# A change to a kernel

A Trainium2 kernel in Tile. Each change is traced through the code before it is run; then its result is given, and at the end why.

## The kernel

This version passes the check below.

~~~python
from contextlib import ExitStack
import numpy as np
import concourse.bass as bass
import concourse.tile as tile
from concourse import mybir
from concourse._compat import with_exitstack
F32 = mybir.dt.float32
F32R = mybir.dt.float32r
BF16 = mybir.dt.bfloat16
AF = mybir.ActivationFunctionType
ALU = mybir.AluOpType
AX = mybir.AxisListType
P = 128
D = 256
HID = 1024
NH = 16
CH = 512
NST = 10
NEG = -1.0e30
LEAD = 24
PMD = 2.0
PND = 2.5
LFRAC = 0.6
NK = 6
NXT = 5
LASTF = 0.0
AVH = 3
NS = 3
@with_exitstack
def kernel_body(
    ctx: ExitStack,
    tc: tile.TileContext,
    x: bass.AP,
    wexp: bass.AP,
    wcon: bass.AP,
    bfly: bass.AP,
    upb: bass.AP,
    brow: bass.AP,
    wproj: bass.AP,
    cmat: bass.AP,
    cmask: bass.AP,
    out: bass.AP,
):
    nc = tc.nc
    NCH = x.shape[0] // CH
    cpool = ctx.enter_context(tc.tile_pool(name="cpool", bufs=1))
    dpool = ctx.enter_context(tc.tile_pool(name="dpool", bufs=1, space=bass.MemoryType.DRAM))
    ps = ctx.enter_context(tc.tile_pool(name="ps", bufs=1, space=bass.MemoryType.PSUM))
    psav = ctx.enter_context(tc.tile_pool(name="psav", bufs=1, space=bass.MemoryType.PSUM))
    def bank(name, tag="x", dt=F32):
        return ps.tile([P, CH], dt, tag=tag, name=name, bufs={"x": 7 - NS, "s": NS}[tag])
    tables = {"cur": None, "last": {}, "n": 0}
    def after(ins, others, reason):
        for o in others:
            tc.add_manual_dep(
                ins.ins, o.ins.name, mybir.DependencyInfo(mybir.DependencyClass.NoSync, mybir.DependencyReason.DATA), reason=reason
            )
    def act(ins, table=None):
        if table is None:
            return ins
        if tables["cur"] != table:
            tables["prev"] = tables["last"].get(tables["cur"], [])[-24:]
            tables["last"][table] = []
            tables["cur"] = table
        after(ins, tables["prev"], "table")
        tables["last"][table].append(ins)
        return ins
    ident = cpool.tile([P, P], F32, tag="ident", name="ident")
    identb = cpool.tile([P, P], BF16, tag="identb", name="identb")
    mask = cpool.tile([P, CH], F32, tag="mask", name="mask")
    hb = cpool.tile([P, D], F32, tag="hb", name="hb")
    mhalf = cpool.tile([P, 4], F32, tag="mhalf", name="mhalf")
    ones = cpool.tile([3, 4, CH], BF16, tag="ones", name="ones")
    beff = cpool.tile([P, 8], F32, tag="beff", name="beff")
    wup_h = cpool.tile([P, 2, HID], F32R, tag="wup_h", name="wup_h")
    wup_l = cpool.tile([P, 2, HID], F32R, tag="wup_l", name="wup_l")
    wdn_h = cpool.tile([P, 8, D], F32R, tag="wdn_h", name="wdn_h")
    wdn_l = cpool.tile([P, 8, D], F32R, tag="wdn_l", name="wdn_l")
    wp_h = cpool.tile([P, 4, 2, D], F32R, tag="wp_h", name="wp_h")
    wp_l = cpool.tile([P, 4, 2, D], F32R, tag="wp_l", name="wp_l")
    avb = [psav.tile([P, CH], F32, tag=f"av{i}", name=f"av{i}") for i in range(1)]
    kd = [[dpool.tile([96, 8, CH], BF16, tag=f"kd{c}_{h}", name=f"kd{c}_{h}") for h in range(2)] for c in range(NCH)]
    qd = [[dpool.tile([96, 8, CH], BF16, tag=f"qd{c}_{h}", name=f"qd{c}_{h}") for h in range(2)] for c in range(NCH)]
    vd = [dpool.tile([P, 4, 4, 4, 17], F32, tag=f"vd{c}", name=f"vd{c}") for c in range(NCH)]
    w0 = ctx.enter_context(tc.tile_pool(name="w0", bufs=1))
    def xhatT(src, name):
        st = w0.tile([P, 4, 6], F32, tag="st", name=f"st{name}", bufs=2)
        mv = w0.tile([P, 4, 2], F32, tag="mv", name=f"mv{name}", bufs=2)
        ve = w0.tile([P, 4], F32, tag="ve", name=f"ve{name}", bufs=2)
        rs = w0.tile([P, 4], F32, tag="rs", name=f"rs{name}", bufs=2)
        xh = w0.tile([P, 4, D], F32, tag="xh", name=f"xh{name}", bufs=1)
        for t in range(4):
            nc.vector.bn_stats(st[:, t, :], src[:, t, :])
            nc.vector.bn_aggr(mv[:, t, :], st[:, t, :])
        nc.gpsimd.tensor_scalar(ve, mv[:, :, 1], 1e-5, None, op0=ALU.add)
        nc.gpsimd.tensor_tensor(rs, ve, mhalf, ALU.pow)
        yield 0.0, 3.4
        for t in range(4):
            nc.vector.tensor_scalar(
                xh[:, t, :], src[:, t, :], mv[:, t, 0:1], rs[:, t : t + 1], op0=ALU.subtract, op1=ALU.mult
            )
        yield 0.0, 1.6
        return (yield from transpose_split(xh, name))
    def transpose_split(src, name):
        th = w0.tile([P, 2, CH], F32R, tag="th", name=f"th{name}", bufs=2)
        tl = w0.tile([P, 2, CH], F32R, tag="tl", name=f"tl{name}", bufs=2)
        for kc in range(2):
            pp = bank(f"ptr{name}{kc}")
            for t in range(4):
                nc.tensor.transpose(pp[:, t * P : (t + 1) * P], src[:, t, kc * P : (kc + 1) * P], ident)
            act(nc.scalar.activation(th[:, kc, :], pp, AF.Identity))
            nc.vector.tensor_tensor(tl[:, kc, :], pp, th[:, kc, :].bitcast(F32), ALU.subtract)
            yield 0.45, 0.0
        yield 0.0, 1.5
        return th, tl
    def prod3(dst, lhs, rhs):
        n = 0
        for kc in range(2):
            for a, b in ((0, 0), (0, 1), (1, 0)):
                nc.tensor.matmul(dst, lhs[a](kc), rhs[b](kc), start=(n == 0), stop=(n == 5))
                n += 1
    def ffn(th, tl, dst, name):
        yb = [bank(f"yb{name}{i}") for i in range(2)]
        def down(m, gh, gl):
            for t in range(4):
                o = yb[t // 2][:, (t % 2) * D : (t % 2 + 1) * D]
                tk = slice(t * P, (t + 1) * P)
                for i, (g, w) in enumerate(((gh, wdn_h), (gh, wdn_l), (gl, wdn_h))):
                    nc.tensor.matmul(
                        o,
                        g[:, tk],
                        w[:, m, :],
                        start=(m == 0 and t % 2 == 0 and i == 0),
                        stop=(m == 7 and t % 2 == 1 and i == 2),
                        skip_group_check=True,
                    )
        pend = []
        for m in range(8):
            pu = bank(f"pu{name}{m}", "x")
            ms = slice(m * P, (m + 1) * P)
            prod3(
                pu,
                [lambda k: wup_h[:, k, ms], lambda k: wup_l[:, k, ms]],
                [lambda k: th[:, k, :], lambda k: tl[:, k, :]],
            )
            g32 = w0.tile([P, CH], F32, tag="g32", name=f"g32{name}{m}", bufs=2)
            gh = w0.tile([P, CH], F32R, tag="gh", name=f"gh{name}{m}", bufs=3)
            gl = w0.tile([P, CH], F32R, tag="gl", name=f"gl{name}{m}", bufs=3)
            act(nc.scalar.activation(gh, pu, AF.Gelu, bias=beff[:, m : m + 1]), "gelu")
            act(nc.scalar.activation(g32, pu, AF.Gelu, bias=beff[:, m : m + 1]), "gelu")
            nc.gpsimd.tensor_tensor(gl, g32, gh.bitcast(F32), ALU.subtract)
            pend.append((m, gh, gl))
            if m == 4:
                nc.gpsimd.tensor_tensor(dst, dst, hb.unsqueeze(1).broadcast_to([P, 4, D]), ALU.add)
            yield 1.3, 0.0
            if len(pend) == 3:
                down(*pend.pop(0))
                yield 1.3, 0.0
        for p in pend:
            down(*p)
            yield 1.3, 0.0
        for i in range(2):
            dv = dst[:, 2 * i : 2 * i + 2, :]
            nc.vector.tensor_tensor(dv, yb[i].rearrange("p (t d) -> p t d", t=2), dv, ALU.add)
        yield "done"
        yield 0.0, 1.0
    x1s = {}
    def part_a(c):
        n = f"a{c}"
        xt = w0.tile([P, 4, D], F32, tag="x", name=f"x{n}", bufs=NXT)
        nc.sync.dma_start(xt, x[c * CH : (c + 1) * CH, :].rearrange("(t p) d -> p t d", p=P))
        yield 0.0, 0.0
        th, tl = yield from xhatT(xt, n)
        yield "head"
        x1 = x1s[c] = xt
        yield from ffn(th, tl, x1, n)
        th, tl = yield from xhatT(x1, n + "b")
        xs = [lambda k: th[:, k, :], lambda k: tl[:, k, :]]
        for j in range(2):
            for half in range(2):
                pq = bank(f"pq{n}{j}{half}")
                hs = slice(half * P, (half + 1) * P)
                prod3(pq, [lambda k: wp_h[:, j, k, hs], lambda k: wp_l[:, j, k, hs]], xs)
                pt = w1.tile([P, 3, CH], BF16, tag="pt", name=f"pt{n}{j}{half}", bufs=2)
                r1 = w1.tile([P, CH], F32, tag="r1", name=f"r1{n}{j}{half}", bufs=2)
                act(nc.scalar.activation(pt[:, 0, :], pq, AF.Identity))
                nc.vector.tensor_tensor(r1, pq, pt[:, 0, :], ALU.subtract)
                act(nc.scalar.activation(pt[:, 1, :], r1, AF.Identity))
                nc.gpsimd.tensor_tensor(pt[:, 2, :], r1, pt[:, 1, :], ALU.subtract)
                d = (qd, kd)[j][c][half]
                dv = d[0:96].rearrange("(r k) h q -> (k h) r q", k=16)
                if j == 1:
                    nc.sync.dma_start(dv[:, 0:3, :], pt)
                    nc.sync.dma_start(dv[:, 3:5, :], pt[:, 0:2, :])
                    nc.sync.dma_start(dv[:, 5, :], pt[:, 0, :])
                else:
                    nc.sync.dma_start(dv[:, 0:3, :], pt[:, 0:1, :].broadcast_to([P, 3, CH]))
                    nc.sync.dma_start(dv[:, 3:5, :], pt[:, 1:2, :].broadcast_to([P, 2, CH]))
                    nc.sync.dma_start(dv[:, 5, :], pt[:, 2, :])
                yield 1.3, 0.3
        vs = w1.tile([P, 4, 4, 4, 17], F32, tag="vs", name=f"vs{n}", bufs=1)
        nc.gpsimd.memset(vs[:, :, :, :, 16], 1.0)
        for i in range(2):
            pv = bank(f"pv{n}{i}")
            for tt in range(2):
                t = 2 * i + tt
                tk = slice(t * P, (t + 1) * P)
                o = pv[:, tt * D : (tt + 1) * D]
                k = 0
                for kc in range(2):
                    for a, b in ((th, wp_h), (th, wp_l), (tl, wp_h)):
                        nc.tensor.matmul(
                            o, a[:, kc, tk], b[:, 2, kc, :], start=(tt == 0 and k == 0), stop=(tt == 1 and k == 5), skip_group_check=True
                        )
                        k += 1
                act(
                    nc.scalar.activation(
                        vs[:, :, t, :, 0:16], o.rearrange("p (g h v) -> p g h v", g=4, h=4), AF.Identity
                    )
                )
            yield 1.4, 0.3
        nc.sync.dma_start(vd[c], vs)
        yield 0.0, 0.0
    attns = {}
    def part_c(c):
        n = f"c{c}"
        th, tl = yield from transpose_split(attns.pop(c), n)
        x1 = x1s.pop(c)
        x2 = x1
        for i in range(2):
            po = bank(f"po{n}{i}")
            for tt in range(2):
                t = 2 * i + tt
                tk = slice(t * P, (t + 1) * P)
                o = po[:, tt * D : (tt + 1) * D]
                k = 0
                for kc in range(2):
                    for a, b in ((th, wp_h), (th, wp_l), (tl, wp_h)):
                        nc.tensor.matmul(
                            o, a[:, kc, tk], b[:, 3, kc, :], start=(tt == 0 and k == 0), stop=(tt == 1 and k == 5), skip_group_check=True
                        )
                        k += 1
            nc.vector.tensor_tensor(
                x2[:, 2 * i : 2 * i + 2, :], po.rearrange("p (t d) -> p t d", t=2), x1[:, 2 * i : 2 * i + 2, :], ALU.add
            )
            yield 1.4, 0.3
        th, tl = yield from xhatT(x2, n + "b")
        yield "head"
        yield from ffn(th, tl, x2, n)
        nc.sync.dma_start(out[c * CH : (c + 1) * CH, :].rearrange("(t p) d -> p t d", p=P), x2)
        yield 0.0, 0.0
    kring = []
    kpos = [0]
    qtiles = {}
    def load_k(c, g, kc, which):
        kt = kring[kpos[0] % NK]
        kpos[0] += 1
        h0 = (g % 2) * 4
        nc.sync.dma_start(kt[0:96], kd[kc][g // 2][:, h0 : h0 + 4, :])
        return kt
    def s_stream(c, g):
        qt = w1.tile([99, 4, CH], BF16, tag="qt", name=f"qt{c}_{g}", bufs=3)
        h0 = (g % 2) * 4
        nc.sync.dma_start(qt[0:96], qd[c][g // 2][:, h0 : h0 + 4, :])
        qtiles[c, g] = qt
        mx = w1.tile([P, 4, 4, NCH], F32, tag="mx", name=f"mx{c}_{g}", bufs=2)
        for kc in range(c + 1):
            kt = load_k(c, g, kc, "s")
            for t in range(4):
                for h in range(4):
                    sp = bank(f"s{c}_{g}_{kc}_{t}_{h}", "s")
                    w = CH if kc < c else (t + 1) * P
                    nc.tensor.matmul(sp[:, :w], qt[0:96, h, t * P : (t + 1) * P], kt[0:96, h, :w], start=True, stop=True)
                    if kc < c:
                        nc.vector.tensor_reduce(out=mx[:, t, h, kc : kc + 1], in_=sp, axis=AX.X, op=ALU.max)
                    else:
                        jk = w1.tile([P, CH], BF16, tag="jk", name="jk", bufs=3)
                        nc.vector.tensor_tensor_reduce(
                            out=jk[:, :w],
                            in0=sp[:, :w],
                            in1=mask[:, CH - w : CH],
                            scale=1.0,
                            scalar=NEG,
                            op0=ALU.add,
                            op1=ALU.max,
                            accum_out=mx[:, t, h, kc : kc + 1],
                        )
                    yield
        nm = w1.tile([P, 4, 4], F32, tag="nm", name=f"nm{c}_{g}", bufs=2)
        r1 = w1.tile([P, 4, 4], F32, tag="nr1", name=f"nr1{c}_{g}", bufs=2)
        mp = w1.tile([P, 4, 3, 4], BF16, tag="mp", name=f"mp{c}_{g}", bufs=2)
        if c == 0:
            nc.gpsimd.tensor_scalar(nm, mx[:, :, :, 0], -1.0, None, op0=ALU.mult)
        else:
            nc.vector.tensor_reduce(out=nm, in_=mx[:, :, :, : c + 1], axis=AX.X, op=ALU.max, negate=True)
        nc.gpsimd.tensor_copy(mp[:, :, 0, :], nm)
        nc.gpsimd.tensor_tensor(r1, nm, mp[:, :, 0, :], ALU.subtract)
        nc.gpsimd.tensor_copy(mp[:, :, 1, :], r1)
        nc.gpsimd.tensor_tensor(mp[:, :, 2, :], r1, mp[:, :, 1, :], ALU.subtract)
        def rows():
            pm = bank(f"pm{c}_{g}", "x", BF16)
            for t in range(4):
                nc.tensor.transpose(pm[:12, t * P : (t + 1) * P], mp[:, t].rearrange("p r h -> p (r h)"), identb)
            mt = w1.tile([12, CH], BF16, tag="mt", name=f"mt{c}_{g}", bufs=2)
            act(nc.scalar.activation(mt, pm[:12, :], AF.Identity))
            for r in range(3):
                nc.sync.dma_start(qt[96 + r : 97 + r, :, :], mt[4 * r : 4 * r + 4, :])
        defer(PMD, ("pm", c, g), rows)
        yield
    def st_stream(c, g):
        qt = qtiles.pop((c, g))
        av = avb[(4 * c + g) % len(avb)]
        nkb = 4 * (c + 1)
        kt = vt = None
        def avmm(kb, ptiles, vt):
            off = max(0, kb - 4 * c) * P
            for h in range(4):
                nc.tensor.matmul(
                    av[32 * h : 32 * h + 17, off:],
                    vt[:, kb % 4, h, :],
                    ptiles[h][:, : CH - off],
                    start=(kb == 0),
                    stop=(kb == nkb - 1),
                    tile_position=(0, 32 * h),
                    skip_group_check=True,
                )
        pend = None
        for kb in range(nkb):
            kc = kb // 4
            if kb % 4 == 0:
                kt = load_k(c, g, kc, "t")
                vt = w1.tile([P, 4, 4, 17], F32, tag="vt", name=f"vt{c}_{g}_{kc}", bufs=3)
                nc.sync.dma_start(vt, vd[kc][:, g])
            off = max(0, kb - 4 * c) * P
            w = CH - off
            pts = []
            for h in range(4):
                sp = bank(f"st{c}_{g}_{kb}_{h}", "x")
                nc.tensor.matmul(
                    sp[:, :w], kt[:, h, (kb % 4) * P : (kb % 4 + 1) * P], qt[:, h, off:], start=True, stop=True
                )
                pt = w1.tile([P, CH], F32, tag="p", name=f"p{c}_{g}_{kb}_{h}", bufs=8)
                act(nc.scalar.activation(pt[:, :w], sp[:, :w], AF.Exp, scale=0.25), "exp")
                if kb >= 4 * c:
                    nc.gpsimd.affine_select(pt[:, :P], pt[:, :P], [[1, P]], ALU.is_ge, 0.0, base=0, channel_multiplier=-1)
                pts.append(pt)
                if h == AVH and pend is not None:
                    yield 0.43
                    avmm(*pend)
                    yield 0.91
                elif h != 0 and h != 2:
                    yield 0.43
            pend = (kb, pts, vt)
        avmm(*pend)
        yield 0.91
        ev = w1.tile([P, CH], F32, tag="ev", name=f"ev{c}_{g}", bufs=2)
        act(nc.scalar.activation(ev, av, AF.Identity))
        def normalize():
            if g == 0:
                attns[c] = w1.tile([P, 4, D], F32, tag="attn", name=f"attn{c}", bufs=2)
            pn = bank(f"pn{c}_{g}")
            for t in range(4):
                nc.tensor.transpose(pn[:, t * P : (t + 1) * P], ev[:, t * P : (t + 1) * P], ident)
            pv = pn.rearrange("p (t h v) -> p t h v", t=4, h=4)
            rc = w1.tile([P, 4, 4], F32, tag="rc", name=f"rc{c}_{g}", bufs=2)
            nc.vector.reciprocal(rc, pv[:, :, :, 16])
            nc.vector.tensor_tensor(
                attns[c][:, :, g * 64 : (g + 1) * 64].rearrange("p t (h v) -> p t h v", h=4),
                pv[:, :, :, 0:16],
                rc.unsqueeze(3).broadcast_to([P, 4, 4, 16]),
                ALU.mult,
            )
        defer(PND, ("pn", c, g), normalize)
        yield 0.0
    now = [0.0]
    deferred = []
    def defer(delay, key, fn):
        deferred.append((now[0] + delay, key, fn))
    def flush(match=None):
        for d in list(deferred):
            if d[0] <= now[0] or (match is not None and match(d[1])):
                deferred.remove(d)
                d[2]()
    groups = [(c, g) for c in range(NCH) for g in range(4)]
    s_units = [16 * (c + 1) + 1 for c, _ in groups]
    def s_all():
        for c, g in groups:
            yield from s_stream(c, g)
    s_iter = s_all()
    s_done = 0
    def s_to(pos):
        nonlocal s_done
        while s_done < pos:
            if next(s_iter, "end") == "end":
                s_done = 1 << 30
            else:
                s_done += 1
    class Lane:
        def __init__(self, gen, start=None):
            self.gen, self.start = gen, start
            self.ready, self.state = 0.0, "new"
        def step(self):
            if self.state == "new":
                self.state = "head"
                if self.start:
                    self.start()
            elif self.state == "at_ffn":
                self.state = "ffn"
            try:
                k = next(self.gen)
            except StopIteration:
                self.state = "end"
                return
            if k == "head":
                self.state = "at_ffn"
            elif k == "done":
                self.state = "tail"
            else:
                now[0] += k[0]
                self.ready = now[0] + k[1]
    def drive(lanes, goal, tick=lambda: None):
        while not goal():
            busy = any(f.state == "ffn" for f in lanes)
            free = [f for f in lanes if f.state != "end" and not (f.state == "at_ffn" and busy)]
            ready = [f for f in free if f.ready <= now[0]]
            if not ready:
                now[0] = min(f.ready for f in free)
                continue
            heads = [f for f in ready if f.state in ("new", "head")]
            (heads or ready)[0].step()
            flush()
            tick()
    fa = [Lane(part_a(c)) for c in range(NCH)]
    fc = [
        Lane(part_c(c), lambda c=c: flush(lambda k: k[0] == "pn" and k[1] == c))
        for c in range(NCH)
    ]
    with tc.tile_pool(name="prep", bufs=1) as prep, tc.tile_pool(name="prep2", bufs=2) as prep2:
        sel = prep.tile([P, 7, 2, P], F32, tag="sel", name="sel")
        bf = prep.tile([P, 2, NST, 8, 2], F32, tag="bf", name="bf")
        we = prep.tile([P, 8, D + 1], F32, tag="we", name="we")
        wc = prep.tile([P, 8, D], F32, tag="wc", name="wc")
        ub = prep.tile([P, 8], F32, tag="ub", name="ub")
        wp = prep.tile([P, 4, 2, D], F32, tag="wp", name="wp")
        br = prep.tile([P, 2, D], F32, tag="br", name="br")
        nc.sync.dma_start(bf, bfly)
        nc.sync.dma_start(sel, cmat[:, P:].rearrange("p (t b q) -> p t b q", t=7, b=2))
        nc.sync.dma_start(wc, wcon)
        nc.sync.dma_start(we, wexp)
        nc.sync.dma_start(ident, cmat[:, :P])
        fa[0].step()
        nc.sync.dma_start(ub, upb)
        nc.sync.dma_start(br[:, 0, :], brow[0:1, :].broadcast_to([P, D]))
        nc.sync.dma_start(br[:, 1, :], brow[1:2, :].broadcast_to([P, D]))
        nc.sync.dma_start(wp, wproj)
        nc.sync.dma_start(mask, cmask)
        nc.gpsimd.memset(mhalf, -0.5)
        nc.gpsimd.memset(ones, 1.0)
        for a in avb:
            nc.vector.memset(a, 0.0)
        def chain(w, order):
            up = order[0] == 0
            cur = prep2.tile([P, 8, P], F32, tag=f"t{w}", name=f"t{w}_0")
            nc.vector.tensor_copy(cur[:, :, 0:2], bf[:, w, order[0], :, :])
            n = 2
            for t in order[1:]:
                new = prep2.tile([P, 8, P], F32, tag=f"t{w}", name=f"t{w}_{t}")
                for b in range(2):
                    pp = bank("pp", "sx"[w])
                    pv = pp[:, : 8 * n].rearrange("p (c j) -> p c j", c=8)
                    nc.tensor.matmul(pv, sel[:, t, b, :], cur[:, :, :n], start=True, stop=True)
                    o = new[:, :, b * n : (b + 1) * n] if up else new[:, :, b : b + 2 * n - 1 : 2]
                    nc.vector.tensor_tensor(o, pv, bf[:, w, t, :, b : b + 1].broadcast_to([P, 8, n]), ALU.mult)
                cur = new
                n *= 2
            return cur
        def cross(src, dst, n, w, t):
            s = 1 << (t - 7)
            for c in range(8):
                b = (c >> (t - 7)) & 1
                tmp = prep2.tile([P, D + 1], F32, tag=f"tb{w}", name="tb", bufs=4)
                nc.scalar.activation(tmp[:, :n], src[:, c, :n], AF.Copy, scale=bf[:, w, t, c, b : b + 1])
                nc.vector.scalar_tensor_tensor(
                    dst[:, c, :n], src[:, c ^ s, :n], bf[:, w, t, c, 1 - b : 2 - b], tmp[:, :n], op0=ALU.mult, op1=ALU.add
                )
        tup = chain(0, [6, 5, 4, 3, 2, 1, 0])
        tdn = chain(1, [0, 1, 2, 3, 4, 5, 6])
        u = prep.tile([P, 8, D + 1], F32, tag="u", name="u")
        for c in range(8):
            pp = bank("pu", "s")
            nc.tensor.matmul(pp[:, : D + 1], tup[:, c, :], we[:, c, :], start=True, stop=True)
            nc.scalar.activation(u[:, c, :], pp[:, : D + 1], AF.Identity)
        cross(u, we, D + 1, 0, 7)
        cross(we, u, D + 1, 0, 8)
        cross(u, we, D + 1, 0, 9)
        u = we
        nc.vector.tensor_tensor(beff, u[:, :, D], ub, ALU.add)
        for m4 in range(2):
            for kc in range(2):
                pp = bank("pt", "s")
                for j in range(4):
                    nc.tensor.transpose(pp[:, j * P : (j + 1) * P], u[:, 4 * m4 + j, kc * P : (kc + 1) * P], ident)
                sl = slice(m4 * CH, (m4 + 1) * CH)
                nc.scalar.activation(wup_h[:, kc, sl], pp, AF.Identity)
                nc.vector.tensor_tensor(wup_l[:, kc, sl], pp, wup_h[:, kc, sl].bitcast(F32), ALU.subtract)
        drive(fa[:1], lambda: fa[0].state == "at_ffn")
        v = prep.tile([P, 8, D], F32, tag="v", name="v")
        cross(wc, v, D, 1, 9)
        cross(v, wc, D, 1, 8)
        cross(wc, v, D, 1, 7)
        for c in range(8):
            pp = bank("pd", "s")
            nc.tensor.matmul(pp[:, :D], tdn[:, c, :], v[:, c, :D], start=True, stop=True)
            wt = prep2.tile([P, D], F32, tag="wt", name="wt")
            nc.scalar.activation(wt, pp[:, :D], AF.Copy, scale=0.5)
            nc.scalar.activation(wdn_h[:, c, :], pp[:, :D], AF.Copy, scale=0.5)
            nc.gpsimd.tensor_tensor(wdn_l[:, c, :], wt, wdn_h[:, c, :].bitcast(F32), ALU.subtract)
        hb2 = prep.tile([P, D], F32, tag="hb2", name="hb2")
        nc.vector.tensor_tensor(hb2, br[:, 0, :], br[:, 1, :], ALU.add)
        nc.vector.tensor_scalar_mul(hb, hb2, 0.5)
        nc.vector.tensor_copy(identb, ident)
        drive(fa[:2], lambda: fa[0].state in ("tail", "end"))
        for j in range(4):
            nc.scalar.activation(wp_h[:, j], wp[:, j], AF.Identity)
            nc.gpsimd.tensor_tensor(wp_l[:, j], wp[:, j], wp_h[:, j].bitcast(F32), ALU.subtract)
    w1 = ctx.enter_context(tc.tile_pool(name="w1", bufs=1))
    for i in range(NK):
        kt = w1.tile([99, 4, CH], BF16, tag=f"kt{i}", name=f"kt{i}")
        nc.sync.dma_start(kt[96:99], ones)
        kring.append(kt)
    if NCH > 1:
        drive(fa[:2], lambda: fa[0].state == "end" and fa[1].state in ("tail", "end"))
    else:
        drive(fa[:1], lambda: fa[0].state == "end")
    s_to(s_units[0])
    queue = []
    for c in range(NCH):
        queue.append([fa[1], fa[2]] if c == 0 and NCH > 2 else [fa[1]] if c == 0 and NCH > 1 else [])
        if c >= 1:
            queue[c].append(fc[c - 1])
            if c + 2 < NCH:
                queue[c].append(fa[c + 2])
    A_COST, C_COST = 36.0, 27.0
    s_start = 0
    pend = []
    for i, (c, g) in enumerate(groups):
        if g == 0:
            pend += queue[c]
            t_fill = sum(C_COST if f in fc else A_COST for f in pend) - (27.0 if c == 0 else 0.0)
            done = 0.0
            total = 4 * (4 * (c + 1) * 1.78)
            el = 0.0 if c + 1 < NCH else -total * LASTF
        if g == 2 and c + 1 < NCH:
            drive(pend, lambda: fa[c + 1].state == "end")
        s_start += s_units[i]
        nxt = s_units[i + 1] if i + 1 < len(groups) else 0
        s_to(s_start)
        flush(lambda k: k == ("pm", c, g))
        lead = min(LEAD, LFRAC * nxt)
        span = total / 4 + t_fill / 4
        eg = 0.0
        t0 = now[0]
        def s_adv():
            f = min(1.0, max((now[0] - t0) / span, eg / (total / 4)))
            s_to(s_start + nxt * f + lead)
        for cost in st_stream(c, g):
            now[0] += cost
            el += cost
            eg += cost
            flush()
            s_adv()
            while pend and done < t_fill * el / (total if el <= total else el):
                free = [f for f in pend if f.ready <= now[0] and f.state != "end"]
                if free and free[0] is not pend[0]:
                    free = [f for f in free if f.state in ("new", "head")]
                if not free:
                    break
                f = free[0]
                if f.state == "at_ffn" and len(pend) > 1 and pend[1].state in ("new", "head"):
                    if pend[1].ready <= now[0]:
                        f = pend[1]
                    else:
                        break
                t1 = now[0]
                f.step()
                done += now[0] - t1
                flush()
                s_adv()
                while f.state == "ffn":
                    t1 = now[0]
                    f.step()
                    done += now[0] - t1
                    flush()
                    s_adv()
                pend = [f for f in pend if f.state != "end"]
    flush(lambda k: True)
    drive(pend + [fc[NCH - 1]], lambda: fc[NCH - 1].state == "end")
def _layout(i):
    f = np.float32
    g = lambda n: np.asarray(i[n])
    x = g("L0_attn_x")[0]
    we = np.concatenate([g("L0_ffn_W_exp").T, g("L0_ffn_b_exp")[:, None]], 1).reshape(8, P, D + 1).transpose(1, 0, 2)
    wc = g("L0_ffn_W_con").reshape(8, P, D).transpose(1, 0, 2)
    def scal(w, transposed):
        i = np.arange(HID)
        o = np.empty((NST, HID, 2), w.dtype)
        for t in range(NST):
            s = 1 << t
            k = (i // (2 * s)) * s + i % s
            r = (i >> t) & 1
            for b in range(2):
                o[t, :, b] = w[t, k, b, r] if transposed(t) else w[t, k, r, b]
        return o.reshape(NST, 8, P, 2).transpose(2, 0, 1, 3)
    bfly = np.stack(
        [scal(g("L0_ffn_up_weights"), lambda t: t < 7), scal(g("L0_ffn_down_weights"), lambda t: t >= 7)], 1
    )
    upb = g("L0_ffn_up_bias").reshape(8, P).T
    brow = np.stack([g("L0_ffn_b_con"), g("L0_ffn_down_bias")])
    qk = lambda w: w.reshape(2, 8, 16, D).transpose(3, 0, 2, 1).reshape(D, D)
    wv = g("L0_attn_WV").reshape(D, D).T
    wo = g("L0_attn_WO").transpose(0, 2, 1).reshape(D, D)
    wproj = np.stack([qk(g("L0_attn_WQ")), qk(g("L0_attn_WK")), wv, wo]).reshape(4, 2, P, D).transpose(2, 0, 1, 3)
    eye = np.eye(P, dtype=f)
    i = np.arange(P)
    sel = [eye[:, (i & ~(1 << t)) | (b << t)] for t in range(7) for b in range(2)]
    cmat = np.concatenate([eye] + sel, 1)
    cmask = np.zeros((P, CH), f)
    cmask[:, CH - P :] = np.where(np.arange(P)[None, :] <= np.arange(P)[:, None], 0.0, NEG)
    r = dict(x=x, wexp=we, wcon=wc, bfly=bfly, upb=upb, brow=brow, wproj=wproj, cmat=cmat, cmask=cmask)
    return {k: np.ascontiguousarray(v) for k, v in r.items()}
def kernel(**inputs):
    import concourse.bacc as _bacc
    from concourse.bass_utils import run_bass_kernel_spmd as _run
    nc = _bacc.Bacc("TRN2", target_bir_lowering=False, num_devices=1)
    arrays, args = {}, []
    for name, a in _layout(inputs).items():
        arrays[f"in_{name}"] = a
        args.append(nc.dram_tensor(f"in_{name}", a.shape, mybir.dt.from_np(a.dtype), kind="ExternalInput").ap())
    shape = arrays["in_x"].shape
    args.append(nc.dram_tensor("out", shape, F32, kind="ExternalOutput").ap())
    with tile.TileContext(nc) as tc:
        kernel_body(tc, *args)
    r = _run(nc, [arrays], core_ids=[0])
    return r.results[0]["out"].reshape(1, *shape)
~~~

## The check

Each version is built for the chip and then run in the instruction-level simulator with its race detector on. The run must end, and the outputs must be finite and agree with the reference within bounds. A version can fail by a data race, a semaphore race, a deadlock, NaN or inf, wrong values, a read of memory that it has not written, or a refusal by the build. The simulator fills memory that was never written with NaN and refuses most reads of bytes that still belong to an earlier tile. Tile gives a tile its slot at its first write; tiles of one tag take their slots in the order in which the code first writes them, while other ready work may be reordered; a deadlock over slots is found when the kernel is built.

## Change 1, to the kernel above

~~~diff
--- before.py
+++ after.py
@@ -19,6 +19,8 @@
 NEG = -1.0e30
 LEAD = 24
 PMD = 2.0
+SRATE = 0.6
+NPRE = 3
 PND = 2.5
 LFRAC = 0.6
 NK = 6
@@ -381,10 +383,14 @@
             if d[0] <= now[0] or (match is not None and match(d[1])):
                 deferred.remove(d)
                 d[2]()
-    groups = [(c, g) for c in range(NCH) for g in range(4)]
+    phases = [[(c, g) for g in range(4) for c in range(min(2, NCH))]]
+    phases += [[(c, g) for g in range(4)] for c in range(2, NCH)]
+    groups = [x for p in phases for x in p]
     s_units = [16 * (c + 1) + 1 for c, _ in groups]
+    pend = []
     def s_all():
         for c, g in groups:
+            drive(pend, lambda: fa[c].state == "end")
             yield from s_stream(c, g)
     s_iter = s_all()
     s_done = 0
@@ -396,8 +402,9 @@
             else:
                 s_done += 1
     class Lane:
-        def __init__(self, gen, start=None):
+        def __init__(self, gen, left, start=None):
             self.gen, self.start = gen, start
+            self.left = left
             self.ready, self.state = 0.0, "new"
         def step(self):
             if self.state == "new":
@@ -417,6 +424,7 @@
                 self.state = "tail"
             else:
                 now[0] += k[0]
+                self.left -= k[0]
                 self.ready = now[0] + k[1]
     def drive(lanes, goal, tick=lambda: None):
         while not goal():
@@ -430,9 +438,9 @@
             (heads or ready)[0].step()
             flush()
             tick()
-    fa = [Lane(part_a(c)) for c in range(NCH)]
+    fa = [Lane(part_a(c), 31.0) for c in range(NCH)]
     fc = [
-        Lane(part_c(c), lambda c=c: flush(lambda k: k[0] == "pn" and k[1] == c))
+        Lane(part_c(c), 26.0, lambda c=c: flush(lambda k: k[0] == "pn" and k[1] == c))
         for c in range(NCH)
     ]
     with tc.tile_pool(name="prep", bufs=1) as prep, tc.tile_pool(name="prep2", bufs=2) as prep2:
@@ -528,73 +536,79 @@
         kt = w1.tile([99, 4, CH], BF16, tag=f"kt{i}", name=f"kt{i}")
         nc.sync.dma_start(kt[96:99], ones)
         kring.append(kt)
-    if NCH > 1:
-        drive(fa[:2], lambda: fa[0].state == "end" and fa[1].state in ("tail", "end"))
-    else:
-        drive(fa[:1], lambda: fa[0].state == "end")
+    since = [None]
+    def early():
+        if fa[0].state != "end":
+            return
+        if since[0] is None:
+            since[0] = now[0]
+        n = s_units[0] if fa[min(1, NCH - 1)].state != "end" else sum(s_units[:2])
+        s_to(min(n, int((now[0] - since[0]) / SRATE)))
+    n = min(NPRE, NCH)
+    drive(fa[:n], lambda: fa[0].state == "end" and fa[n - 1].state in ("tail", "end"), early)
+    pend += [f for f in fa[:n] if f.state != "end"]
     s_to(s_units[0])
-    queue = []
-    for c in range(NCH):
-        queue.append([fa[1], fa[2]] if c == 0 and NCH > 2 else [fa[1]] if c == 0 and NCH > 1 else [])
-        if c >= 1:
-            queue[c].append(fc[c - 1])
-            if c + 2 < NCH:
-                queue[c].append(fa[c + 2])
-    A_COST, C_COST = 36.0, 27.0
+    i = 0
     s_start = 0
-    pend = []
-    for i, (c, g) in enumerate(groups):
-        if g == 0:
-            pend += queue[c]
-            t_fill = sum(C_COST if f in fc else A_COST for f in pend) - (27.0 if c == 0 else 0.0)
-            done = 0.0
-            total = 4 * (4 * (c + 1) * 1.78)
-            el = 0.0 if c + 1 < NCH else -total * LASTF
-        if g == 2 and c + 1 < NCH:
-            drive(pend, lambda: fa[c + 1].state == "end")
-        s_start += s_units[i]
-        nxt = s_units[i + 1] if i + 1 < len(groups) else 0
-        s_to(s_start)
-        flush(lambda k: k == ("pm", c, g))
-        lead = min(LEAD, LFRAC * nxt)
-        span = total / 4 + t_fill / 4
-        eg = 0.0
-        t0 = now[0]
-        def s_adv():
-            f = min(1.0, max((now[0] - t0) / span, eg / (total / 4)))
-            s_to(s_start + nxt * f + lead)
-        for cost in st_stream(c, g):
-            now[0] += cost
-            el += cost
-            eg += cost
-            flush()
-            s_adv()
-            while pend and done < t_fill * el / (total if el <= total else el):
-                free = [f for f in pend if f.ready <= now[0] and f.state != "end"]
-                if free and free[0] is not pend[0]:
-                    free = [f for f in free if f.state in ("new", "head")]
-                if not free:
-                    break
-                f = free[0]
-                if f.state == "at_ffn" and len(pend) > 1 and pend[1].state in ("new", "head"):
-                    if pend[1].ready <= now[0]:
-                        f = pend[1]
-                    else:
-                        break
+    for p, members in enumerate(phases):
+        last = p + 1 == len(phases)
+        if p == 0:
+            pend += fa[n:4]
+        else:
+            pend += [fc[p]] if p > 1 else fc[:2]
+            pend += fa[p + 3 : p + 4]
+        t_fill = sum(f.left for f in pend)
+        done = 0.0
+        total = sum(4 * (c + 1) * 1.78 for c, _ in members)
+        el = -total * LASTF if last else 0.0
+        for c, g in members:
+            s_start += s_units[i]
+            i += 1
+            nxt = s_units[i] if i < len(groups) else 0
+            s_to(s_start)
+            flush(lambda k: k == ("pm", c, g))
+            lead = min(LEAD, LFRAC * nxt)
+            share = 4 * (c + 1) * 1.78
+            span = share * (1 + t_fill / total)
+            eg = 0.0
+            t0 = now[0]
+            def s_adv():
+                f = min(1.0, max((now[0] - t0) / span, eg / share))
+                s_to(s_start + nxt * f + lead)
+            def put(f):
+                nonlocal done
                 t1 = now[0]
                 f.step()
                 done += now[0] - t1
                 flush()
                 s_adv()
-                while f.state == "ffn":
-                    t1 = now[0]
-                    f.step()
-                    done += now[0] - t1
-                    flush()
-                    s_adv()
-                pend = [f for f in pend if f.state != "end"]
+            for cost in st_stream(c, g):
+                now[0] += cost
+                el += cost
+                eg += cost
+                flush()
+                s_adv()
+                while pend and done < t_fill * el / max(total, el):
+                    free = [f for f in pend if f.ready <= now[0] and f.state != "end"]
+                    if free and free[0] is not pend[0]:
+                        free = [f for f in free if f.state in ("new", "head")]
+                    if not free:
+                        break
+                    f = free[0]
+                    if f.state == "at_ffn" and len(pend) > 1 and pend[1].state in ("new", "head"):
+                        if pend[1].ready <= now[0]:
+                            f = pend[1]
+                        else:
+                            break
+                    put(f)
+                    while f.state == "ffn":
+                        put(f)
+                    pend[:] = [f for f in pend if f.state != "end"]
     flush(lambda k: True)
-    drive(pend + [fc[NCH - 1]], lambda: fc[NCH - 1].state == "end")
+    pend.append(fc[NCH - 1])
+    if NCH == 2:
+        pend.insert(0, fc[0])
+    drive(pend, lambda: all(f.state == "end" for f in pend))
 def _layout(i):
     f = np.float32
     g = lambda n: np.asarray(i[n])
~~~

### Trace

1. Hunks in order.
 - Constants `SRATE`, `NPRE = 3`.
 - `groups` now interleaves chunks 0 and 1. `pend` is created early, and `s_all` calls `drive(pend, ...)` before each stream.
 - `Lane` gains `left`, a plain float.
 - The opening drive becomes `drive(fa[:n], ..., early)` with n = min(3, NCH), where it used to be `fa[:2]`.
 - The main loop runs by phase. `fc[:2]` joins in phase 1, then `fc[p]`, and `fa[p+3]` joins each phase. This touches tags `x` (SBUF, 5), `attn` (2), `th`/`tl` (2 each), `xh` (1) and PSUM tag `x` (7 - 3 = 4 banks).
 - The tail drive waits for every lane in `pend`.
 - No operand, dtype, shape or tile size changes.

2. Does `s_all` re-enter itself? `drive` there uses the default tick, and `flush` runs only `rows` or `normalize`, neither of which calls `s_to`. In `early`, `pend` is empty, but the goal is tested first. Before fa[1] ends, the cap is `s_units[0]` = 17, which is 16 units plus the last `yield`, so chunk 1 is not begun. Afterwards the cap is 17 + 33 = 50, which ends at (1,0). No empty `min()` arises.

3. Are the chunk indices right? Phase p ≥ 1 holds c = p + 1. Chunk p is finished by then, so `fc[p]` finds `attns[p]`. For p = 1, fc[0] and fc[1] are both added, after all eight groups of phase 0. `start` flushes the pending normalize. The last lane, `fc[NCH-1]`, is appended at the end. This closes.

4. Do `attn` with 2 slots and `x` with 5 suffice? In phase 0, attn0 and attn1 fill both slots. attn2 is first written by normalize of (2,0), at least 2.5 after that stream. fc[0]'s two transposing steps come early in (2,0)'s fill, or soon after fa[3]'s remainder. For `x`, chunks 0 to 3 and then fa[4] make five. No stop is established here.

5. Next is the opening drive with three lanes (NCH of at least 3; the input shape is not printed, but the `NCH > 2` branches and 5 `x` slots point that way). State on entry: the previous `drive(fa[:2], lambda: fa[0].state in ("tail", "end"))` runs fa[0]'s ffn, about 20.8 units. During it fa[1]'s head, preferred through `heads`, finishes and waits at `at_ffn`. So fa[0] is in `tail` with its first th dead, fa[1] holds one `th`/`tl` pair, and fa[2] is `new`.

6. Running `drive(fa[:3])` by hand with t = 0 at entry:
 - fa[2] is a head: it loads x, then does stats, `yield 0.0, 3.4`, ready at 3.4.
 - fa[0]: `yield 0.0, 1.0`, ready at 1.0.
 - fa[1] enters ffn: m=0 takes now to 1.3.
 - fa[0] starts `xhatT(x1, n + "b")` stats, ready at 4.7.
 - fa[1]: m=1 (2.6), m=2 (3.9).
 - fa[2] writes its `xh`, ready at 5.5.
 - fa[1]: `down` for m=0 (5.2). This first writes both `yb` banks, since `yb[t // 2]` covers t = 0..3.
 - fa[0] writes its `xh`, ready at 6.8.
 - fa[1]: m=3 (6.5).
 - fa[2]: transposes kc=0 and kc=1 (7.4). Its `th` takes the slot fa[0]'s ffn freed.
 - fa[0], ready since 6.8 and first in list order: `transpose_split` kc=0 (7.85), then kc=1 (8.3).

 The `xh` single slot is harmless: fa[2]'s is released by its transposes, which come before fa[0]'s.

7. Question: which `th` slot does fa[0]'s tail get? `th` has `bufs=2`. One is fa[1]'s, read by `prod3` until m=7 of its ffn. The other is fa[2]'s, last read by fa[2]'s ffn, which has not begun because `busy` holds it at `at_ffn`. So `act(nc.scalar.activation(th[:, kc, :], pp, AF.Identity))` of fa[0] must wait until fa[1]'s m=7 matmuls have run.

8. What does fa[0] hold meanwhile? Its two `pp = bank(f"ptr{name}{kc}")` tiles use tag `x`. Their first writes are `nc.tensor.transpose`, which need only `xh` and `ident`, so both get banks. Neither can be released before the blocked activation and the subtract that reads `pp`.

9. Bank count for tag `x`, 4 in all: fa[1]'s yb0 and yb1, held until `dv` is added after m=7, plus fa[0]'s ptr0 and ptr1. That is 4 of 4. fa[1]'s next `pu` (m=4) is written after them in code, so under the tag's order it cannot overtake them. The earlier pu of m=0..3 and fa[2]'s ptr banks drain, but give no extra bank.

10. Could reordering of ready work free one? fa[1]'s pu for m=4 needs a bank. The banks belong to yb (released after m=7, which follows m=4) and to ptr (released once `th` gets a slot). That slot needs fa[1]'s m=7 or fa[2]'s ffn. fa[2]'s pu tiles are also later in tag `x`. The cycle closes on itself.

11. Would the opposite order of fa[0] and fa[2] avoid it? Then fa[0]'s tail takes the free `th`, and fa[2]'s two ptr banks wait beside the two yb banks. fa[0]'s `pq` projections and fa[1]'s pu need banks too, so the outcome is the same.

12. Why did the earlier drive survive? With `fa[:2]`, the only holders were fa[1]'s th and fa[0]'s tail th, 2 of 2. In the old fill loop, `while f.state == "ffn"` ran an ffn without stepping a third lane amid it. The third lane is what removes this bound.

13. Other places: `flush` keys are unchanged. The `pm` rows still precede `st_stream` through `flush(lambda k: k == ("pm", c, g))`. `qt` has 3 slots, and `s_to` runs ahead by at most `nxt + LEAD`, so (0,g), (1,g) and the next group fit as long as the stream stays near.

14. Weighing: no new wrong index or unwritten read was found. The slot cycle over `th` and PSUM tag `x` is fixed by the code order, and is met before the attention loop. The one doubt is a shape with fewer than three chunks. The forecast is a deadlock found at the build.

Verdict before the run: it deadlocks (chance of passing: 10 in 100).

### Result

The version deadlocked.

~~~text
DeadlockException: Deadlock detected!
Tile xa5_7434 (needed by I-7435, InstDMACopy from kernel.py::173) is waiting for a slot of tag 'x' of pool 'w0' (bufs=5); all of that tag's slots are held by xa0_141, xa1_525, xa2_792, xa3_1737, xa4_4543.
Tile vsa1_1505 (needed by I-1506, InstMemset from kernel.py::204) is waiting for a slot of tag 'vs' of pool 'w1' (bufs=1); all of that tag's slots are held by vsa0_1070.
Tile tha0b_914 (needed by I-921, InstActivation from kernel.py::113) is waiting for a slot of tag 'th' of pool 'w0' (bufs=2); all of that tag's slots are held by tha1_612, tha2_898.
Tile pua14_942 (needed by I-943, InstMatmult from kernel.py::122) is waiting for a slot of tag 'x' of pool 'ps' (bufs=4); all of that tag's slots are held by ptra0b0_916, ptra0b1_923, yba10_809, yba11_810.
If the tiles on a line above must be live at the same time, raise bufs= for their tag or give some of them another tag.
  line 655, in kernel: with tile.TileContext(nc) as tc:
~~~

## Trying a fix

Steps 7 to 10 found it: `tha0b_914` waits on tag `th` (bufs=2), held by `tha1_612` and `tha2_898`; `pua14_942` waits on the 4 banks held by `ptra0b0_916`, `ptra0b1_923`, `yba10_809`, `yba11_810`. A repair can keep started lanes to two, in `drive` and the fill loop.

~~~diff
--- before.py
+++ after.py
@@ -427,8 +427,10 @@
                 self.left -= k[0]
                 self.ready = now[0] + k[1]
+    def full(f):
+        return f.state == "new" and sum(o.state not in ("new", "end") for o in fa + fc) > 1
     def drive(lanes, goal, tick=lambda: None):
         while not goal():
             busy = any(f.state == "ffn" for f in lanes)
-            free = [f for f in lanes if f.state != "end" and not (f.state == "at_ffn" and busy)]
+            free = [f for f in lanes if f.state != "end" and not (f.state == "at_ffn" and busy) and not full(f)]
             ready = [f for f in free if f.ready <= now[0]]
             if not ready:
@@ -590,5 +592,5 @@
                 s_adv()
                 while pend and done < t_fill * el / max(total, el):
-                    free = [f for f in pend if f.ready <= now[0] and f.state != "end"]
+                    free = [f for f in pend if f.ready <= now[0] and f.state != "end" and not full(f)]
                     if free and free[0] is not pend[0]:
                         free = [f for f in free if f.state in ("new", "head")]
~~~

Each started lane holds one live `th`/`tl` pair, so with at most two started lanes every new pair finds a slot whose readers come earlier in the code, and its `ptr` banks drain. When `full` holds a lane back, some started lane is free to step, so `min()` is not empty. No memory is added. Risks left: single-slot `xh` written by one lane and transposed in the other order, and `attn` with two slots if `fc[0]` starts late. Both seem less likely than a pass. Chance of passing: 71 in 100.

The patched version passed the check.

The run confirms that two started lanes are enough to clear the deadlock; the patched version was not run on a chip. The patch cures the fault but orders more than needed: `full` also holds back a third lane's load and statistics, which take no `th`, so `NPRE = 3` loses its three-lane overlap. The branch `f = pend[1]` does not ask `full`. The forecast's `xh` and `attn` risks did not show, and no hunk was tested alone.

## Why change 1 failed

Tiles of one tag are first written in code order, as stated under the check, so a lane that holds PSUM banks until it gets an SBUF slot may wait for that slot only if the reads that free it can run without one of those banks being released. That is sure where all of them, and all that they wait for in turn, stand earlier in the code. Here they stand later, behind `pua14`, which needs one of the four banks that are held. Before the change `drive(fa[:2], ...)` had two lanes for two `th` slots, so every earlier reader of a reused slot was already written. The `vsa1` and `xa5` lines are likely consequences.

On a chip. The build stops while the instructions are being ordered, so no program exists and nothing reaches a chip.

The trace in hindsight. Steps 6 to 10 decided it, and their holders and timeline hold against the message and the code. Step 5 inferred at least three chunks from unprinted shapes; xa5 shows at least six, which also settles the doubt in step 14. Step 11, on the opposite order, was not run. Step 4's doubt over five `x` slots was likely not a separate fault: the patched version leaves `NXT` at 5 and passes.

To carry over. When a change lets one more software-pipelined lane interleave, count for each shared tag the slots held at the worst moment, and check whether a lane can take PSUM banks and then wait for an SBUF slot whose holder still needs one of those banks later in the tag's order.
